# Causal latent attention, recurrent gated feed-forward and gated delta-rule layer

A Trainium2 kernel in Tile, and a series of changes to it. Each change is traced through the code, then its result is given.

`attention` walks 16 units of four heads: in `quad`, TensorE scores one unit's rows for their maxima while it scores the previous unit transposed for the exponentials, and `values` follows two steps behind. Each head's scores go to a PSUM tile of their own from the seven slots of tag `s`; ScalarE takes the exponentials and VectorE the maxima. `feed_and_delta` weaves recurrent gate groups with feed-forward results, then runs a step loop that carries the chunks of the delta rule, the normalisation of later blocks and the start of the second feed-forward pass. The arrays `k.x1`, `k.x2` and `k.x3` pass results between stages through DRAM, and `k.xnT` holds transposed normalised inputs in SBUF. Both parts issue their work in code order under `tc.manual_schedule()`, and Tile supplies semaphores and slots for the accesses in that order.

## The inputs

The reference program's inputs, by name, type and shape:

~~~text
L0_attn_a_x: float32 [4, 1024, 256]
L0_attn_a_W_dq: float32 [128, 256]
L0_attn_a_W_uq: float32 [256, 128]
L0_attn_a_W_dkv: float32 [128, 256]
L0_attn_a_W_uk: float32 [256, 128]
L0_attn_a_W_uv: float32 [256, 128]
L0_attn_a_W_o: float32 [256, 256]
L0_attn_b_conv_w: float32 [256, 4]
L0_attn_b_Wq: float32 [256, 128]
L0_attn_b_Wk: float32 [256, 128]
L0_attn_b_Wv: float32 [256, 256]
L0_attn_b_Wb: float32 [256, 4]
L0_attn_b_Wg: float32 [256, 256]
L0_attn_b_norm_w: float32 [64]
L0_attn_b_Wo: float32 [256, 256]
L0_ffn_wf: float32 [256, 256]
L0_ffn_uf: float32 [256, 256]
L0_ffn_bf: float32 [256]
L0_ffn_wi: float32 [256, 256]
L0_ffn_ui: float32 [256, 256]
L0_ffn_bi: float32 [256]
L0_ffn_wc: float32 [256, 256]
L0_ffn_uc: float32 [256, 256]
L0_ffn_bc: float32 [256]
L0_ffn_wo: float32 [256, 256]
L0_ffn_uo: float32 [256, 256]
L0_ffn_bo: float32 [256]
L0_ffn_in_c: float32 [256]
~~~

## The kernel

This version passes the check below. Parts that the changes do not touch are left out, as marked.

~~~python
import math
from contextlib import ExitStack
import concourse.bass as bass
import concourse.tile as tile
from concourse import mybir
from concourse.bass import ds
from concourse.masks import make_identity
from concourse._compat import with_exitstack
F32 = mybir.dt.float32
BF16 = mybir.dt.bfloat16
AF = mybir.ActivationFunctionType
ALU = mybir.AluOpType
AX = mybir.AxisListType
PSUM = bass.MemoryType.PSUM
P = 128
B, T, C = 4, 1024, 256
KC = C // P
TT = 32
NTL = T // TT
EPS = 1e-5
NEG = -1e30
NH, HS = 16, 16
QL = KVL = 128
H, DK, DV = 4, 32, 64
class Ctx:
    pass
def attention(k, w, x):
    nc, tc = k.nc, k.tc
    NT = T // P
    NG = NH // 4
    NU = B * NG
    ROW = HS
    STEPS = [
# ... lines 34 to 37 left out
    with ExitStack() as es:
        wp = es.enter_context(tc.tile_pool(name="a_w", bufs=1))
        big = es.enter_context(tc.tile_pool(name="a_big", bufs=1))
        sm = es.enter_context(tc.tile_pool(name="a_sm", bufs=2))
        dr = es.enter_context(tc.tile_pool(name="a_dram", bufs=2, space=bass.MemoryType.DRAM))
        pys = es.enter_context(tc.tile_pool(name="a_psy", bufs=1, space=PSUM))
        pss = es.enter_context(tc.tile_pool(name="a_pss", bufs=7, space=PSUM))
        batches = [Ctx() for _ in range(B)]
        units = [Ctx() for _ in range(NU)]
        for i, u in enumerate(units):
            u.b, u.g = divmod(i, NG)
        def load(b):
            bt = batches[b]
            bt.xn = {}
            bt.xa = big.tile([P, NT, C], F32, tag="xa", name="xa", bufs=3)
            for q in range(2):
                nc.sync.dma_start(
                    out=bt.xa[:, ds(4 * q, 4), :],
                    in_=x[b, ds(q * 512, 512), :].rearrange("(n p) d -> p n d", p=P),
                )
        load(0)
        wdqT = wp.tile([P, KC, QL], F32, name="wdqT")
        wdkvT = wp.tile([P, KC, KVL], F32, name="wdkvT")
        nc.scalar.dma_start(out=wdkvT, in_=w["W_dkvT"].rearrange("(k p) m -> p k m", p=P))
        nc.scalar.dma_start(out=wdqT, in_=w["W_dqT"].rearrange("(k p) m -> p k m", p=P))
        wq = wp.tile([P, C], F32, name="wq")
        wk = wp.tile([P, C], F32, name="wk")
        ve = wp.tile([P, C], F32, name="ve")
        mask = wp.tile([P, 512], F32, name="mask")
        nc.gpsimd.memset(mask, 0.0)
        nc.gpsimd.affine_select(
            out=mask[:, 384:], in_=mask[:, 384:], compare_op=ALU.is_ge, fill=NEG, base=0,
            pattern=[[-1, P]], channel_multiplier=1,
        )
        identb = wp.tile([P, P], BF16, name="identb")
        nc.vector.tensor_copy(identb, k.ident)
        mb = wp.tile([P, P], BF16, name="mb")
        nc.gpsimd.memset(mb, 0.0)
        nc.gpsimd.affine_select(
            out=mb, in_=mb, compare_op=ALU.is_ge, fill=NEG, base=0,
            pattern=[[1, P]], channel_multiplier=-1,
        )
        kbuf = [wp.tile([P, T], F32, name=f"k{i}") for i in range(3)]
        qbuf = [wp.tile([P, T], F32, name=f"q{i}") for i in range(3)]
        for i, t in enumerate(kbuf + qbuf):
            (nc.vector if i % 2 else nc.gpsimd).memset(t, 0.0)
        vb = [wp.tile([P, NT, NH, 32], F32, name=f"vb{i}") for i in range(2)]
        for t in vb:
            nc.gpsimd.memset(t, 0.0)
            nc.gpsimd.memset(t[:, :, :, ROW : ROW + 1], 1.0)
        prep = sm.tile([P, 4, 512], F32, tag="p", name="prep", bufs=3).rearrange("p j t -> p (j t)")
        wdq = prep[:, 0:C]
        wuq, wuk, wuv = (
# ... lines 91 to 94 left out
        neg = sm.tile([P, 4, 512], F32, tag="p", name="neg", bufs=3).rearrange("p j t -> p (j t)")
# ... lines 96 to 102 left out
        for t in kbuf:
            nc.sync.dma_start(out=t[ds(ROW, 4, step=32), :], in_=neg)
        ps = pss.tile([P, KC, P], F32, tag="s", name="ps_wq")
        for kc in range(KC):
            nc.tensor.transpose(ps[:, kc, :], wuq[:, kc, :], k.ident)
        nc.scalar.activation(wq, ps.rearrange("p k m -> p (k m)"), AF.Copy, scale=1.0 / math.sqrt(HS))
        ps = pss.tile([P, KVL], F32, tag="s", name="ps_p1")
# ... lines 110 to 112 left out
        ps = pss.tile([P, C], F32, tag="s", name="ps_ke")
        nc.tensor.matmul(ps, p1, wdq, start=True, stop=True)
        nc.vector.tensor_copy(wk, ps)
        ps = pss.tile([P, C], F32, tag="s", name="ps_ve")
# ... lines 117 to 119 left out
        def stats(b, c):
            bt = batches[b]
            st = sm.tile([P, 2, 6], F32, tag="stats", name="stats")
            mv = sm.tile([P, 2, 2], F32, tag="mv", name="mv")
            rs = sm.tile([P, 2], F32, tag="rs", name="rs")
# ... lines 125 to 130 left out
            for i in range(2):
                xn = sm.tile([P, C], F32, tag="xn", name="xn", bufs=4)
# ... lines 133 to 136 left out
        def turn(b, c, after=False):
            bt = batches[b]
            if c == 0 and not after:
                bt.xnT = big.tile([P, KC, NT, P], F32, tag="xnT", name="xnT")
            ps = pss.tile([P, KC, 2, P], F32, tag="s", name="ps_ln")
# ... lines 142 to 150 left out
        def latent(b, n, name, wt):
            bt = batches[b]
            if n == 0:
                setattr(bt, name, big.tile([P, T], F32, tag=name, name=name))
            ps = pss.tile([P, 512], F32, tag="s", name="ps_lat")
            for kc in range(KC):
                nc.tensor.matmul(
                    ps, wt[:, kc, :], bt.xnT[:, kc, ds(4 * n, 4), :].rearrange("p n t -> p (n t)"),
                    start=kc == 0, stop=kc == KC - 1,
                )
            nc.scalar.copy(getattr(bt, name)[:, ds(n * 512, 512)], ps)
        def vals(b, j):
            bt = batches[b]
            ps = pss.tile([P, 2, C], F32, tag="s", name="ps_v")
            for i in range(2):
                nc.tensor.matmul(ps[:, i, :], bt.ckv[:, ds((j + i) * P, P)], ve, start=True, stop=True)
            nc.scalar.copy(
                vb[b % 2][:, ds(j, 2), :, 0:HS], ps.rearrange("p n (h d) -> p n h d", d=HS)
            )
        def feature(b, mc, n, name, wt, src):
            bt = batches[b]
            if mc == n == 0:
                setattr(bt, name, big.tile([P, KC, T], F32, tag=name, name=name))
            ps = pss.tile([P, 512], F32, tag="s", name="ps_f")
            nc.tensor.matmul(
                ps, wt[:, ds(mc * P, P)], getattr(bt, src)[:, ds(n * 512, 512)], start=True, stop=True
            )
            nc.scalar.copy(getattr(bt, name)[:, mc, ds(n * 512, 512)], ps)
        def heads(i):
# ... lines 180 to 184 left out
            for dst, src in ((u.k, bt.kall), (u.q, bt.qall)):
                for j in range(4):
# ... lines 187 to 189 left out
                    )
        def normed(b, after=False):
            out = [lambda c=c: stats(b, c) for c in range(0, NT, 2)]
            for i, c in enumerate(range(0, NT, 2)):
                out.insert(min(2 * i + 2, len(out)), lambda c=c: turn(b, c, after))
            return out
# ... lines 196 to 208 left out
        def first_cells(g):
            f = k.f
            ps = pss.tile([P, KC], F32, tag="s", name="ps_z0")
# ... lines 212 to 219 left out
            else:
                nc.vector.tensor_tensor(f["z" + g], ps, f["b" + g], ALU.add)
        def rows(j):
            return ds(32 * j, 32)
        def quad(i, s):
            first = units[i + 1] if i + 1 < NU else None
            second = units[i] if i >= 0 else None
            qt, c0, n, half, kt = STEPS[s]
            if second is not None:
                p = sm.tile([P, 4, 512], F32, tag="p", name="p", bufs=3)
                second.p[s] = p
                q0 = 512 - n
            if first is not None and s == 0:
                first.m = sm.tile([P, 2, 4, 4], F32, tag="m", name="m")
                first.m0 = sm.tile([P, 4, 4], F32, tag="m0", name="m0")
            kinds = []
            if first is None or second is None:
                kinds.append([(first is not None, j) for j in range(4)])
            else:
                kinds += [[(False, 2), (True, 0), (False, 3), (True, 1)]]
                kinds += [[(False, 0), (True, 2), (False, 1), (True, 3)]]
            def make(kind):
                tiles = []
                diag = kt >= 4 * half
                for one, j in kind:
                    ps = pss.tile([P, 512], F32, tag="s", name="ps_s1" if one else "ps_s2")
                    tiles.append(ps)
                    if diag and not one:
                        nc.tensor.matmul(ps[:, :P], identb, mb, start=True, stop=True)
                for (one, j), ps in zip(kind, tiles):
                    if one:
                        nc.tensor.matmul(
                            ps[:, :n], first.q[rows(j), ds(qt * P, P)], first.k[rows(j), ds(c0, n)],
                            start=True, stop=True,
                        )
                    else:
                        nc.tensor.matmul(
                            ps[:, :n], second.k[rows(j), ds(kt * P, P)],
                            second.q[rows(j), ds(half * 512 + q0, n)], start=not diag, stop=True,
                            skip_group_check=diag,
                        )
                for (one, j), ps in zip(kind, tiles):
                    if not one:
                        nc.scalar.activation(p[:, j, q0:], ps[:, :n], AF.Exp)
                        continue
                    if c0 + n == (qt + 1) * P:
                        junk = sm.tile([P, 512], BF16, tag="junk", name="junk")
                        nc.vector.tensor_tensor_reduce(
                            out=junk[:, :n], in0=ps[:, :n], in1=mask[:, 512 - n :], scale=1.0,
                            scalar=-3e38 if qt < 4 else first.m0[:, j, qt - 4 : qt - 3],
                            op0=ALU.add, op1=ALU.max, accum_out=first.m[:, qt // 4, j, qt % 4 : qt % 4 + 1],
                        )
                    else:
                        nc.vector.tensor_reduce(
                            first.m0[:, j, qt - 4 : qt - 3], ps[:, :n], AX.X, ALU.max
                        )
            make(kinds[0])
            yield
            for kind in kinds[1:]:
                make(kind)
            yield
        def greatest(i, half):
            u = units[i]
            ps = pss.tile([16, P], F32, tag="s", name="ps_m")
            nc.tensor.transpose(ps, u.m[:, half].rearrange("p j q -> p (j q)"), k.ident)
            mT = sm.tile([16, P], F32, tag="mT", name="mT")
            nc.scalar.copy(mT, ps)
            d = dr.tile([16, P], F32, tag="md", name="md")
            nc.sync.dma_start(out=d, in_=mT)
            nc.sync.dma_start(
                out=u.q[ds(ROW, 4, step=32), ds(half * 512, 512)],
                in_=d.rearrange("(j q) t -> j (q t)", j=4),
            )
        def values(i, s):
            u = units[i]
            _, _, n, half, kt = STEPS[s]
            q0 = 512 - n
            last = kt == 4 * half + 3
            if kt == 0:
                u.y = pys.tile([P, 512], F32, tag="y", name="ps_y")
            for j in range(4):
                nc.tensor.matmul(
                    u.y[ds(32 * j, 32), q0:], vb[u.b % 2][:, kt, 4 * u.g + j, :], u.p[s][:, j, q0:],
                    start=kt == 0, stop=last,
                )
            if last:
                u.ys = sm.tile([P, 512], F32, tag="ys", name="ys")
                nc.scalar.copy(u.ys, u.y)
        def weighed(i, half):
            u = units[i]
            xa = batches[u.b].xa
            pt = pss.tile([P, 4, 4, 32], F32, tag="s", name="ps_yT")
# ... lines 312 to 315 left out
            rec = sm.tile([P, 4, 4], F32, tag="rec", name="rec")
            nc.vector.reciprocal(rec, pt[:, :, :, ROW])
            yt = sm.tile([P, 4, 4, HS], F32, tag="yt", name="yt")
# ... lines 319 to 328 left out
        LAG = 2
        with tc.manual_schedule():
# ... lines 331 to 338 left out
            for i in range(-1, NU):
                if i >= 0 and i % NG == 0 and i // NG + 1 < B:
                    rest += of_batch(i // NG + 1)
                if i > NG and i % NG == 1:
                    late = normed(i // NG - 1, True)
                    early = rest[: (len(rest) + 1) // 2] if i // NG + 1 < B else rest
                    rest = rest[len(early) :]
                    mixed = [(j / len(late), f) for j, f in enumerate(late)]
                    mixed += [((j + 0.5) / len(early), f) for j, f in enumerate(early)]
                    rest = [f for _, f in sorted(mixed, key=lambda a: a[0])] + rest
                if i == NG + 1:
                    rest.append(k.scale_ffn)
                    rest += [lambda g=g: first_cells(g) for g in "fic"]
                left = NG - 1 - i % NG if i >= 0 else 1
                share = -(-len(rest) // left) if left > 0 else len(rest)
                places = [[] for _ in range(24)]
                for a, f in enumerate(rest[:share]):
                    places[2 + a * 21 // max(share, 1)].append(f)
                rest = rest[share:]
                if i + 1 < NU:
                    places[10].append(lambda i=i: greatest(i + 1, 0))
                if 0 <= i < NU - 2:
                    places[18 if i % NG == 2 else 4].append(lambda i=i: heads(i + 2))
                if i >= 0:
                    units[i].p = {}
                    places[0].insert(0, lambda i=i: greatest(i, 1))
                    places[13].insert(0, lambda i=i: weighed(i, 0))
                if i >= 1:
                    places[5].insert(0, lambda i=i: weighed(i - 1, 1))
                for s in range(12):
                    run = quad(i, s)
                    next(run)
                    for f in places[2 * s]:
                        f()
                    at = i * 12 + s - LAG
                    if at >= 0:
                        values(*divmod(at, 12))
                    next(run)
                    for f in places[2 * s + 1]:
                        f()
                if i == 1:
                    k.load_ffn()
# ... lines 381 to 385 left out
def feed_and_delta(k, w, out):
    nc, tc, f = k.nc, k.tc, k.f
    GT = 8
    SUB = 7
    LAG = GT + SUB + 3
    W = TT + 1
    with ExitStack() as es:
        wp = es.enter_context(tc.tile_pool(name="d_w", bufs=1))
        hp = es.enter_context(tc.tile_pool(name="d_h", bufs=6))
        big = es.enter_context(tc.tile_pool(name="d_big", bufs=1))
        sm = es.enter_context(tc.tile_pool(name="d_sm", bufs=1))
        kp = es.enter_context(tc.tile_pool(name="d_keep", bufs=LAG))
        io = es.enter_context(tc.tile_pool(name="d_io", bufs=2))
        gp = es.enter_context(tc.tile_pool(name="d_g", bufs=6))
        cp = es.enter_context(tc.tile_pool(name="d_cell", bufs=4))
        dr = es.enter_context(tc.tile_pool(name="d_dram", bufs=2, space=bass.MemoryType.DRAM))
        pps = es.enter_context(tc.tile_pool(name="d_ps", bufs=2, space=PSUM))
        pzu = es.enter_context(tc.tile_pool(name="d_psz", bufs=1, space=PSUM))
        poo = es.enter_context(tc.tile_pool(name="d_pso", bufs=1, space=PSUM))
        pq = es.enter_context(tc.tile_pool(name="d_ps4", bufs=1, space=PSUM))
        wa = wp.tile([P, KC, 2 * P + H], F32, name="wa")
        wv = wp.tile([P, KC, C], F32, name="wv")
        wg = wp.tile([P, KC, C], F32, name="wg")
        wo = wp.tile([P, KC, C], F32, name="wo")
        cw = wp.tile([P, KC, 4], F32, name="cw")
        normw = wp.tile([P, 1], F32, name="normw")
# ... lines 412 to 419 left out
        half = wp.tile([P, H], F32, name="half")
        nc.gpsimd.memset(half, 0.5)
        mp = wp.tile([P, B, TT], F32, name="mp")
# ... lines 423 to 432 left out
        def clear():
            for i in range(3):
                inv.append(cp.tile([P, H, P], F32, tag="cell", name="inv"))
                nc.gpsimd.memset(inv[i], 0.0)
        sbd = wp.tile([P, B, C], F32, name="sbd")
        nc.gpsimd.memset(sbd, 0.0)
        hist = wp.tile([P, KC, B, 3], F32, name="hist")
        nc.gpsimd.memset(hist, 0.0)
        BT = 4
        BL = BT * TT
# ... lines 443 to 445 left out
        def enter(n):
            bl = blocks[n]
            bl.x = io.tile([P, BT, C], F32, tag="xb", name="xb", bufs=1)
            for b in range(B):
                nc.sync.dma_start(
                    out=bl.x[ds(b * TT, TT)],
                    in_=k.x2[b, ds(n * BL, BL), :].rearrange("(c t) d -> t c d", t=TT),
                )
        def stats(o, i):
            st = sm.tile([P, 2, 6], F32, tag="stats", name="stats")
            o.mv = sm.tile([P, 2, 2], F32, tag="mv", name="mv", bufs=2)
            for j in range(2):
                nc.vector.bn_stats(st[:, j, :], o.x[:, 2 * i + j, :])
                nc.vector.bn_aggr(o.mv[:, j, :], st[:, j, :])
        def spread(o):
            rs = o.rs = sm.tile([P, 2, 2], F32, tag="rs", name="rs")
            nc.gpsimd.tensor_scalar(rs[:, :, 0], o.mv[:, :, 1], EPS, None, ALU.add)
            nc.gpsimd.tensor_tensor(rs[:, :, 0], rs[:, :, 0], k.mhalf[:, 0:2], ALU.pow)
            nc.gpsimd.tensor_tensor(rs[:, :, 1], o.mv[:, :, 0], rs[:, :, 0], ALU.mult)
            nc.gpsimd.tensor_scalar(rs[:, :, 1], rs[:, :, 1], -1.0, None, ALU.mult)
        def norm(o, i):
            o.xn = []
            for j in range(2):
                xn = sm.tile([P, C], F32, tag="xn", name="xn", bufs=2)
                nc.scalar.activation(
                    xn, o.x[:, 2 * i + j, :], AF.Identity, bias=o.rs[:, j, 1:2], scale=o.rs[:, j, 0:1]
                )
                o.xn.append(xn)
        def padded(n):
            bl = blocks[n]
            bl.xp = big.tile([P, KC, B, 3 + BL], F32, tag="xp", name="xp")
            nc.gpsimd.tensor_copy(bl.xp[:, :, :, 0:3], hist)
        def norm_T(n, i):
            bl = blocks[n]
            ps = pps.tile([P, KC, B, 2, TT], F32, tag="ps1", name="ps_ln")
            for j in range(2):
                for kc in range(KC):
                    nc.tensor.transpose(ps[:, kc, :, j, :], bl.xn[j][:, ds(kc * P, P)], k.ident)
            nc.scalar.copy(
                bl.xp[:, :, :, ds(3 + 2 * i * TT, 2 * TT)], ps.rearrange("p k b c t -> p k b (c t)")
            )
            if i == 1:
                nc.gpsimd.tensor_copy(hist, bl.xp[:, :, :, BL:])
        def tap(n, kc):
            bl = blocks[n]
            if kc == 0:
                bl.h = hp.tile([P, KC, BT, B, TT], F32, tag="h", name="h")
            if kc == 0:
                bl.ch = []
            bl.ch.append(gp.tile([P, B, BL], F32, tag="g", name="ch"))
            nc.scalar.activation(bl.ch[kc], bl.xp[:, kc, :, 0:BL], AF.Copy, scale=cw[:, kc, 0:1])
        def conv(n, kc):
            bl = blocks[n]
            for i in range(1, 4):
                nc.vector.scalar_tensor_tensor(
                    bl.ch[kc], bl.xp[:, kc, :, ds(i, BL)], cw[:, kc, i : i + 1], bl.ch[kc], ALU.mult, ALU.add
                )
        def silu(n, kc):
            bl = blocks[n]
            nc.scalar.activation(
                bl.h[:, kc].rearrange("p c b t -> p b c t"),
                bl.ch[kc].rearrange("p b (c t) -> p b c t", t=TT), AF.Silu,
            )
        def hT(c, kc):
            return blocks[c // BT].h[:, kc, c % BT].rearrange("p b t -> p (b t)")
        def project(dst, c, wt):
            for kc in range(KC):
                nc.tensor.matmul(dst, hT(c, kc), wt[:, kc, :], start=kc == 0, stop=kc == KC - 1)
        def keys(c):
            r = tiles[c]
            pa = pps.tile([P, 2 * P + H], F32, tag="ps1", name="ps_kq")
            project(pa, c, wa)
            r.k = kp.tile([P, P], F32, tag="k", name="k", bufs=LAG + 1)
            r.q = sm.tile([P, P + H], F32, tag="q", name="q", bufs=2)
            nc.scalar.copy(r.k, pa[:, 0:P])
            nc.scalar.copy(r.q, pa[:, P:])
            r.sq = sm.tile([P, 2 * H, DK], F32, tag="sq", name="sq")
            sq = r.sq.rearrange("p h d -> p (h d)")
            nc.scalar.activation(sq[:, 0:P], r.k, AF.Square)
            nc.scalar.activation(sq[:, P:], r.q[:, 0:P], AF.Square)
        def lengths(c):
            r = tiles[c]
            rn = sm.tile([P, 2 * H], F32, tag="rn", name="rn")
# ... lines 529 to 536 left out
            r.nq = kp.tile([P, H], F32, tag="nq", name="nq", bufs=LAG + 1)
            nc.gpsimd.tensor_scalar(r.nq, rn[:, H:], EPS, None, ALU.mult)
        def vals(c):
            r = tiles[c]
            pv = pps.tile([P, C], F32, tag="ps1", name="ps_v")
            project(pv, c, wv)
            r.v = sm.tile([P, C], F32, tag="v", name="v", bufs=2)
            nc.scalar.copy(r.v, pv)
        def turn(c):
            r = tiles[c]
            pt = pps.tile([P, 2, P], F32, tag="ps1", name="ps_T")
            nc.tensor.transpose(pt[:, 0, :], r.k, k.ident)
            nc.tensor.transpose(pt[:, 1, :], r.q[:, 0:P], k.ident)
            r.kv = kp.tile([P, 4 * P], F32, tag="kv", name="kv")
            r.T = r.kv[:, 0 : 2 * P].rearrange("p (a t) -> p a t", a=2)
            nc.scalar.copy(r.T, pt)
        def products(c):
            r, g = tiles[c], groups[c // GT]
            ps = pq.tile([P, H, 512], F32, tag="ps4", name="ps_a")
# ... lines 556 to 558 left out
            if c % GT == 0:
                g.a = dr.tile([GT, B, H, TT, W], F32, tag="ad", name="ad")
            at = gp.tile([P, H, B, W], F32, tag="g", name="at")
# ... lines 562 to 571 left out
        def scores(t):
            r = tiles[t]
            ps = pq.tile([P, H, 512], F32, tag="ps4", name="ps_p")
# ... lines 575 to 577 left out
            r.pm = sm.tile([P, H, P], F32, tag="pm", name="pm")
# ... lines 579 to 582 left out
        def fetch(g):
            g.m = big.tile([P, TT, W], F32, tag="m", name="m")
            nc.sync.dma_start(out=g.m, in_=g.a.rearrange("c b h j i -> (c b h) j i"))
        def substitution(g):
            m = g.m
            g.c = sm.tile([P, 2, TT], F32, tag="gc", name="gc")
# ... lines 589 to 597 left out
            yield 1400
            def finish(c0, n):
                cols = m[:, :, ds(c0, n)]
                nc.gpsimd.tensor_tensor(
                    cols, cols, g.c[:, 0].unsqueeze(2).broadcast_to([P, TT, n]), ALU.mult
                )
                nc.gpsimd.affine_select(
                    out=cols, in_=cols, compare_op=ALU.is_ge, fill=0.0, base=c0,
                    pattern=[[-1, TT], [1, n]], channel_multiplier=0,
                )
                nc.gpsimd.tensor_copy(diag[:, ds(c0, n)], g.c[:, 0, ds(c0, n)])
            for j in range(1, TT - 1):
                n = TT - 1 - j
                t = sm.tile([P, 256], F32, tag="mt", name="mt", bufs=2)
# ... lines 612 to 623 left out
            g.d = dr.tile([GT, B, H, TT, TT], F32, tag="md", name="md")
            nc.sync.dma_start(out=g.d.rearrange("c b h j i -> (c b h) j i"), in_=m[:, :, 0:TT])
            yield 0
        TOTAL = 1400 + sum(2 * j * (TT - 1 - j) + 200 for j in range(1, TT - 1))
# ... lines 628 to 640 left out
        def place(c):
            r, g = tiles[c], groups[c // GT]
            r.inv = inv[c % len(inv)]
            for b in range(B):
                nc.sync.dma_start(
                    out=r.inv[ds(b * TT, TT), :, ds(b * TT, TT)],
                    in_=g.d[c % GT, b].rearrange("h j i -> j h i"),
                )
        def from_state(t):
            r = tiles[t]
            r.po = poo.tile([P, C], F32, tag="o", name="ps_o")
# ... lines 652 to 654 left out
            pz = pzu.tile([P, C], F32, tag="zu", name="ps_z")
            for a, dst in ((0, pz), (1, r.po)):
# ... lines 657 to 662 left out
                if a == 0:
                    z = sm.tile([P, C], F32, tag="z", name="z")
                    nc.vector.tensor_tensor(z, r.z, pz, ALU.subtract)
                    r.z = z
        def solve(t):
            r = tiles[t]
            pu = pzu.tile([P, C], F32, tag="zu", name="ps_u")
            for h in range(H):
                cols = ds(h * DV, DV)
                nc.tensor.matmul(pu[:, cols], r.inv[:, h, :], r.z[:, cols], start=True, stop=True)
            r.u = sm.tile([P, C], F32, tag="u", name="u")
            nc.scalar.copy(r.u, pu)
        def state(t):
# ... lines 676 to 678 left out
            pd = pq.tile([P, B, 512], F32, tag="ps4", name="ps_d")
# ... lines 680 to 687 left out
        def gate(t):
            r = tiles[t]
            pg = pps.tile([P, C], F32, tag="ps1", name="ps_g")
            project(pg, t, wg)
            r.gs = sm.tile([P, C], F32, tag="gs", name="gs", bufs=2)
            nc.scalar.activation(r.gs, pg, AF.Silu)
        def within(t):
            r = tiles[t]
            for h in range(H):
                cols = ds(h * DV, DV)
                nc.tensor.matmul(
                    r.po[:, cols], r.pm[:, h, :], r.u[:, cols], start=t == 0, stop=True,
                    skip_group_check=True,
                )
            r.osq = sm.tile([P, H, DV], F32, tag="osq", name="osq")
            nc.scalar.activation(r.osq.rearrange("p h d -> p (h d)"), r.po, AF.Square)
        def scale(t):
            r = tiles[t]
            r.og = sm.tile([P, H, DV], F32, tag="og", name="og", bufs=2)
            nc.vector.tensor_tensor(r.og.rearrange("p h d -> p (h d)"), r.po, r.gs, ALU.mult)
            ms = sm.tile([P, H], F32, tag="ms", name="ms")
            nc.vector.tensor_reduce(ms, r.osq, AX.X, ALU.add)
            nc.gpsimd.tensor_scalar(ms, ms, 1.0 / DV, None, ALU.mult)
            nc.gpsimd.tensor_tensor(ms, ms, r.nq, ALU.add)
            nc.gpsimd.tensor_tensor(ms, ms, k.mhalf[:, 0:H], ALU.pow)
            nc.gpsimd.tensor_tensor(r.og, r.og, ms.unsqueeze(2).broadcast_to([P, H, DV]), ALU.mult)
        def turn_out(t):
            r = tiles[t]
            pt = pps.tile([P, KC, P], F32, tag="ps1", name="ps_oT")
            for kc in range(KC):
                nc.tensor.transpose(pt[:, kc, :], r.og[:, ds(2 * kc, 2), :], k.ident)
            r.oT = sm.tile([P, KC, P], F32, tag="oT", name="oT")
            nc.scalar.copy(r.oT, pt)
        def regain(n):
            bl = blocks[n]
            bl.r = io.tile([P, BT, C], F32, tag="xr", name="xr")
            for b in range(B):
                nc.sync.dma_start(
                    out=bl.r[ds(b * TT, TT)],
                    in_=k.x2[b, ds(n * BL, BL), :].rearrange("(c t) d -> t c d", t=TT),
                )
        def result(t):
            r, bl = tiles[t], blocks[t // BT]
            pf = pps.tile([P, C], F32, tag="ps1", name="ps_f")
            for kc in range(KC):
                nc.tensor.matmul(pf, r.oT[:, kc, :], wo[:, kc, :], start=kc == 0, stop=kc == KC - 1)
            y = sm.tile([P, C], F32, tag="f", name="f", bufs=2)
# ... lines 735 to 745 left out
        e = wp.tile([P, NTL // BT // 2, C], F32, name="e")
        def half_gates(n, banks, cellp):
# ... lines 748 to 750 left out
            def flush():
                now, cells.late = cells.late, []
                for a in now:
                    a()
            def begin(t, m, j):
# ... lines 756 to 760 left out
                ps = cells.ps[j] = pool.tile([P, 512], F32, tag=tag, name="ps_gate")
# ... lines 762 to 768 left out
            def end(t, m, j):
                flush()
                for kc in range(KC):
                    nc.tensor.matmul(
                        cells.ps[j], f["u" + "fic"[j]][:, kc, ds(m * P, P)], cellp.get(of[t - 1], kc),
                        start=False, stop=kc == KC - 1,
                    )
                cells.late.append(lambda: act(t, m, j))
            def act(t, m, j):
                bias = f[("z" if t == 0 else "b") + "fic"[j]]
                a = gp.tile([P, 512], F32, tag="g", name="gate")
                nc.scalar.activation(
                    a, cells.ps[j], AF.Tanh, bias=bias[:, m : m + 1], scale=0.5 if j < 2 else 1.0
                )
                cells.act.append(a)
                if j == 2:
                    acts = cells.act
                    cells.late.append(lambda: combine(t, m, acts))
# ... lines 787 to 813 left out
        class OfRing:
            def new(self, new, m):
                new.append(cp.tile([P, 512], F32, tag="cell", name="cell"))
                return new[m]
            def get(self, cur, m):
                return cur[m]
        class OfBlocks:
            def new(self, new, m):
                if m == 0:
                    new.append(hp.tile([P, KC, BT, B, TT], F32, tag="h", name="cell"))
                return self.get(new, m)
            def get(self, cur, m):
                return cur[0][:, m].rearrange("p c b t -> p (c b t)")
        of_ring, of_blocks = OfRing(), OfBlocks()
        steps_banks = [(pzu, "zu"), (poo, "o")]
        def extra(q, cellp, new):
            ps = pps.tile([P, C], F32, tag="ps1", name="ps_e")
            for kc in range(KC):
                nc.tensor.matmul(
                    ps, cellp.get(new, kc)[:, ds(q % 4 * P, P)], f["uo"][:, kc, :], start=kc == 0,
                    stop=kc == KC - 1,
                )
            nc.vector.tensor_tensor(e[:, q % 4, :], ps, f["bo"], ALU.add)
        posns = [Ctx() for _ in range(NTL // BT)]
        def residual(q, x, name):
            posns[q].x = io.tile([P, B, C], F32, tag="xi", name=name)
            nc.sync.dma_start(out=posns[q].x, in_=x[:, ds(q * P, P), :].rearrange("b p d -> p b d"))
        def fed(q, b, to, bank=(pps, "ps1")):
            x = posns[q].x
            ps = bank[0].tile([P, C], F32, tag=bank[1], name="ps_h")
            for kc in range(KC):
                nc.tensor.matmul(
                    ps, k.xnT[:, kc, b, ds(q * P, P)], f["wo"][:, kc, :], start=kc == 0, stop=kc == KC - 1
                )
            h = sm.tile([P, C], F32, tag="hh", name="hh", bufs=2)
            nc.vector.tensor_tensor(h, ps, e[:, q % 4, :], ALU.add)
            nc.scalar.activation(h, h, AF.Tanh)
            nc.gpsimd.tensor_tensor(x[:, b, :], x[:, b, :], h, ALU.add)
            if b == B - 1:
                nc.sync.dma_start(out=to[:, ds(q * P, P), :].rearrange("b p d -> p b d"), in_=x)
        def turned(o, dst):
            ps = pps.tile([P, KC, 2, P], F32, tag="ps1", name="ps_ln")
            for j in range(2):
                for kc in range(KC):
                    nc.tensor.transpose(ps[:, kc, j, :], o.xn[j][:, ds(kc * P, P)], k.ident)
            nc.scalar.copy(dst, ps)
        def woven(groups, shadows):
            done = 0
            for i, g in enumerate(groups):
                g()
                upto = len(shadows) * (i + 1) // len(groups)
                for a in shadows[done:upto]:
                    a()
                done = upto
            for a in shadows[done:]:
                a()
        def last_norms():
            o = Ctx()
            def get(n):
                o.x = io.tile([P, 4, C], F32, tag="xi", name="xl")
                nc.sync.dma_start(
                    out=o.x, in_=k.x1[B - 1, ds(n * 512, 512), :].rearrange("(n p) d -> p n d", p=P)
                )
            parts = []
            for n in range(2):
                parts.append(lambda n=n: get(n))
                for i in range(2):
                    at = n * 512 + i * 2 * P
                    parts.append(lambda i=i: (stats(o, i), spread(o)))
                    parts.append(lambda i=i: norm(o, i))
                    parts.append(lambda at=at: turned(
                        o, k.xnT[:, :, B - 1, ds(at, 2 * P)].rearrange("p k (n t) -> p k n t", n=2)
                    ))
            return parts
        def second_norm(q, i):
            return [
                lambda: stats(posns[q], i), lambda: spread(posns[q]), lambda: norm(posns[q], i),
                lambda: turned(posns[q], k.xnT[:, :, ds(2 * i, 2), ds(q * P, P)]),
            ]
        with tc.manual_schedule():
            NQ = NTL // BT
# ... lines 895 to 897 left out
            LEAD = 12
            shadows = [lambda q=q: extra(q, of_ring, new) for q in range(NQ // 2)]
            for q in range(2):
                shadows.append(lambda q=q: residual(q, k.x1, "x1"))
                shadows += [lambda q=q, b=b: fed(q, b, k.x2) for b in range(B)]
                if q == 0:
                    shadows.append(lambda: enter(0))
            for i in range(2):
                shadows.append(lambda i=i: stats(blocks[0], i))
                shadows.append(lambda i=i: (spread(blocks[0]), norm(blocks[0], i)))
                if i == 0:
                    shadows.append(lambda: padded(0))
                shadows.append(lambda i=i: norm_T(0, i))
            shadows.append(lambda: enter(1))
            for kc in range(KC):
                shadows.append(lambda kc=kc: (tap(0, kc), conv(0, kc)))
            for kc in range(KC):
                shadows.append(lambda kc=kc: silu(0, kc))
            shadows.append(lambda: stats(blocks[1], 0))
            woven(gates[:LEAD], shadows)
            gates = gates[LEAD:]
            GATES = 8
            places = {}
            for j, a in enumerate(gates):
                places.setdefault(j * GATES // len(gates), []).append(a)
            feed = {}
            for q in range(2, NQ):
                for b in range(B):
                    if q == 2:
                        s = b // 2
                    elif q == 3:
                        s = 2 + b
                    elif q == 4:
                        s = GATES + b // 2
                    else:
                        s = BT * (q - 5) + GATES + 2 + b
                    feed.setdefault(s, []).append((q, b))
            later = {}
            for q in range(NQ):
                for i in range(2):
                    s = max(NTL + 2 * q + i, BT * q + LAG + 8 + i)
                    if s < NTL + LAG + 1:
                        later[s] = (q, i)
            SECOND = max(s for s, (q, i) in later.items() if q == 3) + 1
            for s in range(NTL + LAG + 1):
                c = s if s < NTL else None
                c1 = s - 1 if 0 <= s - 1 < NTL else None
                t = s - LAG if 0 <= s - LAG < NTL else None
                t1 = s - LAG - 1 if 0 <= s - LAG - 1 < NTL else None
                tn = s - LAG + 1 if 0 <= s - LAG + 1 < NTL else None
                n, i = s // BT + 1, s % BT
                normed = n < len(blocks) and i < 2
                convolved = n < len(blocks) and i >= 2
                fill = places.get(s, [])
                if s == SECOND:
                    gates = half_gates(0, [(pps, "ps1")], of_blocks)
                if s >= SECOND:
                    fill, gates = gates[:3], gates[3:]
                def gate_part():
                    if fill:
                        fill.pop(0)()
                feeding = feed.get(s, [])
                bank = steps_banks[s % 2] if GATES <= s < LAG - 1 else (pps, "ps1")
                second = second_norm(*later[s]) if s in later else None
                soon, early = later.get(s + 1), later.get(s + 3)
                if (s - 1) % GT == 0 and 0 < (s - 1) // GT <= len(groups):
                    fetch(groups[(s - 1) // GT - 1])
                if tn is not None:
                    place(tn)
                if t is not None and t % BT == 0:
                    regain(t // BT)
                for q, b in feeding:
                    if b == 0:
                        residual(q, k.x1, "x1")
                if t is not None:
                    from_state(t)
                    scores(t)
                if normed:
                    spread(blocks[n])
                if second is not None:
                    second[1]()
                if c1 is not None:
                    turn(c1)
                    lengths(c1)
# ... lines 982 to 1028 left out
                if normed:
                    norm_T(n, i)
                if i == 2 and n + 1 < len(blocks):
                    enter(n + 1)
                if second is not None:
                    second[3]()
                if soon is not None:
                    second_norm(*soon)[0]()
                if convolved:
                    silu(n, i - 2)
                if i == 3 and n + 1 < len(blocks):
                    stats(blocks[n + 1], 0)
            rest = [(q, i) for q in range(NQ) for i in range(2) if (q, i) not in later.values()]
            shadows = []
            for q, i in rest:
                if i == 0 and q not in [a for a, _ in later.values()]:
                    shadows.append(lambda q=q: residual(q, k.x3, "x3"))
                shadows += second_norm(q, i)
            woven(gates, shadows)
            new = cells.new
            shadows = [lambda q=q: extra(q, of_blocks, new) for q in range(NQ // 2)]
            for q in range(NQ // 2):
                shadows.append(lambda q=q: residual(q, k.x3, "x3"))
                shadows += [lambda q=q, b=b: fed(q, b, out) for b in range(B)]
            woven(half_gates(1, steps_banks, of_blocks), shadows)
            new = cells.new
            for q in range(NQ // 2, NQ):
                extra(q, of_blocks, new)
            for q in range(NQ // 2, NQ):
                residual(q, k.x3, "x3")
                for b in range(B):
                    fed(q, b, out)
@with_exitstack
def model_kernel(ctx, tc, w, out):
    nc = tc.nc
    k = Ctx()
    k.nc, k.tc = nc, tc
    const = ctx.enter_context(tc.tile_pool(name="const", bufs=1))
    dram = ctx.enter_context(tc.tile_pool(name="dram", bufs=1, space=bass.MemoryType.DRAM))
    k.ident = const.tile([P, P], F32, name="ident")
    make_identity(nc, k.ident)
    k.mhalf = const.tile([P, 8], F32, name="mhalf")
    nc.gpsimd.memset(k.mhalf, -0.5)
    k.xnT = const.tile([P, KC, B, T], F32, name="xnT")
    k.x1, k.x2, k.x3 = (dram.tile([B, T, C], F32, name=f"x{i}") for i in (1, 2, 3))
    f = k.f = {}
    for g in "fico":
        for a in "wu":
            f[a + g] = const.tile([P, KC, C], F32, name=f"ffn_{a}{g}")
    for n in ("bf", "bi", "bc", "in_c", "zf", "zi", "zc"):
        f[n] = const.tile([P, KC], F32, name=f"ffn_{n}")
    f["bo"] = const.tile([P, C], F32, name="ffn_bo")
    def load_ffn():
        for g in "fico":
            for a in "wu":
                nc.sync.dma_start(out=f[a + g], in_=w[f"{a}{g}T"].rearrange("(k p) m -> p k m", p=P))
        for n in ("bf", "bi", "bc", "in_c"):
            nc.sync.dma_start(out=f[n], in_=w[n].rearrange("(k p) -> p k", p=P))
        nc.sync.dma_start(out=f["bo"], in_=w["bo"].partition_broadcast(P))
    def scale_ffn():
        for g in "fico":
            nc.gpsimd.tensor_scalar(f["u" + g], f["u" + g], 0.5, None, ALU.mult)
        for n in ("bf", "bi"):
            nc.gpsimd.tensor_scalar(f[n], f[n], 0.5, None, ALU.mult)
    k.load_ffn, k.scale_ffn = load_ffn, scale_ffn
    attention(k, w, w["x"])
    feed_and_delta(k, w, out)
_INS = [
# ... lines 1097 to 1126 left out
def kernel(**inputs):
# ... lines 1128 to 1134 left out
    for name, of, transposed in _INS:
# ... lines 1136 to 1138 left out
        args[name] = nc.dram_tensor(
            f"in_{name}_dram", a.shape, _mybir.dt.from_np(a.dtype), kind="ExternalInput"
        ).ap()
    out = nc.dram_tensor("out_0_dram", (B, T, C), F32, kind="ExternalOutput").ap()
# ... lines 1143 to 1147 left out
~~~

## The check

Each version is built for the chip and then run in the instruction-level simulator with its race detector on. The run must end, and the outputs must be finite and agree with the reference within bounds. A version can fail by a data race (a PSUM bank conflict among them), a semaphore race, a deadlock, NaN or inf, wrong values, a read of memory that it has not written, or a refusal by the build. The simulator fills memory that was never written with NaN and refuses most reads of bytes that still belong to an earlier tile. Tile gives a tile its slot at its first write; tiles of one tag take their slots in the order in which the code first writes them, while other ready work may be reordered; a deadlock over slots is found when the kernel is built.

## Change 1, to the kernel above

~~~diff
--- before.py
+++ after.py
@@ -865,8 +865,6 @@
                 for a in shadows[done:upto]:
                     a()
                 done = upto
-            for a in shadows[done:]:
-                a()
         def last_norms():
             o = Ctx()
             def get(n):
@@ -923,10 +921,8 @@
             feed = {}
             for q in range(2, NQ):
                 for b in range(B):
-                    if q == 2:
-                        s = b // 2
-                    elif q == 3:
-                        s = 2 + b
+                    if q < 4:
+                        s = BT * (q - 2) + b
                     elif q == 4:
                         s = GATES + b // 2
                     else:
@@ -952,7 +948,7 @@
                 if s == SECOND:
                     gates = half_gates(0, [(pps, "ps1")], of_blocks)
                 if s >= SECOND:
-                    fill, gates = gates[:3], gates[3:]
+                    fill, gates = gates[:4], gates[4:]
                 def gate_part():
                     if fill:
                         fill.pop(0)()
~~~

The change removes `woven`'s closing loop over leftover shadows, spreads the `fed` calls for `q` 2 and 3 one per step, and takes four gates per step from `SECOND` on. Two things are to be checked: whether every entry of `gates[:4]` is popped from `fill` by a `gate_part()` call in its step, and whether `gates` is non-empty at each `woven` call that has shadows to run.

`gate_part` pops one entry of `fill` per call, and its call sites are not printed. `later` puts `q == 3` at steps 38 and 39, so `SECOND` is 40 and `gates[:4]` alters nothing before step 40. In `woven` the last pass has `upto` equal to `len(shadows)`, so the removed loop had work only for an empty `groups`; the call ahead of the step loop passes `gates[:LEAD]`.

What decides comes at step 2. With `s = BT * (q - 2) + b`, the `fed` calls of block 2 fall at steps 0, 1, 2 and 3. `fed` stores its tile only under `if b == B - 1:`, so rows 256 to 383 are stored at step 3. At step 2, `n` is 1 and `i` is 2, so `enter(n + 1)` reads `k.x2[b, ds(n * BL, BL), :]` for block 2: those same rows.

The read is issued before the write, so nothing can make it wait for the data. It fetches DRAM that was never written, which is NaN. Block 3 repeats the fault, read at step 6 and stored at step 7, but step 2 comes first.

Verdict: it produces NaN or inf.

Result: the version produced NaN or inf.

~~~text
NonfiniteError: x2_69 has 32768 nan elements, 100%
~~~

## Change 2, to the kernel above

~~~diff
--- before.py
+++ after.py
@@ -70,7 +70,7 @@
             pattern=[[-1, P]], channel_multiplier=1,
         )
         identb = wp.tile([P, P], BF16, name="identb")
-        nc.vector.tensor_copy(identb, k.ident)
+        nc.scalar.copy(identb, k.ident)
         mb = wp.tile([P, P], BF16, name="mb")
         nc.gpsimd.memset(mb, 0.0)
         nc.gpsimd.affine_select(
@@ -82,9 +82,10 @@
         for i, t in enumerate(kbuf + qbuf):
             (nc.vector if i % 2 else nc.gpsimd).memset(t, 0.0)
         vb = [wp.tile([P, NT, NH, 32], F32, name=f"vb{i}") for i in range(2)]
-        for t in vb:
-            nc.gpsimd.memset(t, 0.0)
-            nc.gpsimd.memset(t[:, :, :, ROW : ROW + 1], 1.0)
+        def clear_values():
+            for t in vb:
+                nc.gpsimd.memset(t, 0.0)
+                nc.gpsimd.memset(t[:, :, :, ROW : ROW + 1], 1.0)
         prep = sm.tile([P, 4, 512], F32, tag="p", name="prep", bufs=3).rearrange("p j t -> p (j t)")
         wdq = prep[:, 0:C]
         wuq, wuk, wuv = (
~~~

The change copies `k.ident` into `identb` on ScalarE instead of VectorE and moves the memsets of the two `vb` tiles into a function, `clear_values`. Two things are to be checked: whether `identb` holds the exact bf16 identity before the mask matmuls read it, and whether the columns of `vb` from `ROW` on, which `vals` does not write, are set before `values` reads them.

`k.ident` holds only 0 and 1, and both are exact in bf16. `nc.scalar.copy(identb, k.ident)` applies no scale or bias, and it stands in code before the matmuls `nc.tensor.matmul(ps[:, :P], identb, mb, start=True, stop=True)`, so Tile makes TensorE wait for it. The engine changes and the contents of `identb` do not.

Each `vb` tile is `[P, NT, NH, 32]`. `vals` writes `vb[b % 2][:, ds(j, 2), :, 0:HS]`, which is columns 0 to 15 of each head. Columns 16 to 31 were set by the two memsets: zeros, with 1.0 at `ROW` = 16. Those memsets now stand inside `def clear_values():`, and the diff adds no call to it, so they never run.

The first `values` call, for unit 0 at step 0, takes `vb[u.b % 2][:, kt, 4 * u.g + j, :]` as the stationary operand, all 32 columns of `vb[0]`. Sixteen of them were never written, so the read is refused. A chip would be harmed too: column `ROW` supplies the sum of weights that `nc.vector.reciprocal(rec, pt[:, :, :, ROW])` inverts.

Verdict: it reads memory that it has not written, or goes out of bounds.

Result: the version read memory that it had not written, or went out of bounds.

~~~text
RuntimeError: Attempt to read data for sbuf tensor vb0_138 (id: 40) accessed memory that's partially uninitialized
~~~

## Change 3, to the kernel above

~~~diff
--- before.py
+++ after.py
@@ -851,6 +851,44 @@
             nc.gpsimd.tensor_tensor(x[:, b, :], x[:, b, :], h, ALU.add)
             if b == B - 1:
                 nc.sync.dma_start(out=to[:, ds(q * P, P), :].rearrange("b p d -> p b d"), in_=x)
+        def ahead(q, i):
+            p = posns[q]
+            x = kp.tile([P, 2, C], F32, tag="kv", name="xe")
+            nc.sync.dma_start(
+                out=x, in_=k.x3[ds(2 * i, 2), ds(q * P, P), :].rearrange("b p d -> p b d")
+            )
+            h = kp.tile([P, 2, C], F32, tag="kv", name="he")
+            for j in range(2):
+                ps = pps.tile([P, C], F32, tag="ps1", name="ps_h")
+                for kc in range(KC):
+                    nc.tensor.matmul(
+                        ps, k.xnT[:, kc, 2 * i + j, ds(q * P, P)], f["wo"][:, kc, :], start=kc == 0,
+                        stop=kc == KC - 1,
+                    )
+                nc.vector.tensor_tensor(h[:, j, :], ps, f["bo"], ALU.add)
+            p.ahead = getattr(p, "ahead", []) + [(x, h)]
+        def last_results(new):
+            due = []
+            def add(q, i, x, h):
+                (nc.gpsimd if i == 0 else nc.vector).tensor_tensor(x, x, h, ALU.add)
+                nc.sync.dma_start(
+                    out=out[ds(2 * i, 2), ds(q * P, P), :].rearrange("b p d -> p b d"), in_=x
+                )
+            for q in range(NTL // BT // 2, NTL // BT):
+                ps = pps.tile([P, C], F32, tag="ps1", name="ps_e")
+                for kc in range(KC):
+                    nc.tensor.matmul(
+                        ps, of_blocks.get(new, kc)[:, ds(q % 4 * P, P)], f["uo"][:, kc, :],
+                        start=kc == 0, stop=kc == KC - 1,
+                    )
+                for i, (x, h) in enumerate(posns[q].ahead):
+                    nc.vector.tensor_tensor(h, h, ps.unsqueeze(1).broadcast_to([P, 2, C]), ALU.add)
+                    nc.scalar.activation(h, h, AF.Tanh)
+                while due:
+                    add(*due.pop(0))
+                due += [(q, i, x, h) for i, (x, h) in enumerate(posns[q].ahead)]
+            for a in due:
+                add(*a)
         def turned(o, dst):
             ps = pps.tile([P, KC, 2, P], F32, tag="ps1", name="ps_ln")
             for j in range(2):
@@ -1050,14 +1088,10 @@
             for q in range(NQ // 2):
                 shadows.append(lambda q=q: residual(q, k.x3, "x3"))
                 shadows += [lambda q=q, b=b: fed(q, b, out) for b in range(B)]
+            for q in range(NQ // 2, NQ):
+                shadows += [lambda q=q, i=i: ahead(q, i) for i in range(2)]
             woven(half_gates(1, steps_banks, of_blocks), shadows)
-            new = cells.new
-            for q in range(NQ // 2, NQ):
-                extra(q, of_blocks, new)
-            for q in range(NQ // 2, NQ):
-                residual(q, k.x3, "x3")
-                for b in range(B):
-                    fed(q, b, out)
+            last_results(cells.new)
 @with_exitstack
 def model_kernel(ctx, tc, w, out):
     nc = tc.nc
~~~

The change computes the output projections of the last four position blocks early, in `ahead`, and finishes them in `last_results` with the second half's cells. Two things are to be checked: whether the `xe` and `he` tiles held until `last_results` fit the slots of tag `kv`, and whether `k.x3` and `k.xnT` hold their final values for those blocks when `ahead` reads them.

`kp` has `bufs=LAG`, and `LAG` is 8 + 7 + 3 = 18. A `kv` tile is `4 * P` = 512 floats per partition, and `xe` and `he` are 2 x 256 = 512, so the slot size stays. `ahead` runs for `q` 4 to 7 and `i` 0 and 1: eight calls, 16 tiles held until `last_results`. The earlier `kv` tiles belong to the chunks of the step loop, which ends in code before the first `ahead`. Sixteen tiles fit 18 slots, so no held tile waits on another.

The step loop ends at step 50, where `t1` is 31, the last chunk. After it, the printed `fed` calls write only `out`, so `k.x3` is final. `later` covers every `(q, i)` but (6, 1), (7, 0) and (7, 1); `rest` runs these in `woven(gates, shadows)`, before the last `woven`. Every `turned` write to `k.xnT` therefore precedes `ahead`, and Tile orders the reads after it. The sum of `ps`, `f["bo"]` and `ps_e`, then `AF.Tanh`, then `x`, is what `extra` and `fed` formed.

Verdict: it passes the check.

Result: the version passed the check.

## Change 4, on top of change 3

~~~diff
--- before.py
+++ after.py
@@ -76,6 +76,12 @@
         nc.gpsimd.affine_select(
             out=mb, in_=mb, compare_op=ALU.is_ge, fill=NEG, base=0,
             pattern=[[1, P]], channel_multiplier=-1,
+        )
+        ma = wp.tile([P, P], BF16, name="ma")
+        nc.gpsimd.memset(ma, 0.0)
+        nc.gpsimd.affine_select(
+            out=ma, in_=ma, compare_op=ALU.is_ge, fill=NEG, base=0,
+            pattern=[[-1, P]], channel_multiplier=1,
         )
         kbuf = [wp.tile([P, T], F32, name=f"k{i}") for i in range(3)]
         qbuf = [wp.tile([P, T], F32, name=f"q{i}") for i in range(3)]
@@ -273,6 +279,43 @@
                         nc.vector.tensor_reduce(
                             first.m0[:, j, qt - 4 : qt - 3], ps[:, :n], AX.X, ALU.max
                         )
+            def blocks():
+                ps1 = ps2 = None
+                if second is not None:
+                    ps2 = pss.tile([P, 4, P], F32, tag="s", name="ps_s2")
+                    nc.tensor.matmul(
+                        ps2, identb, mb.unsqueeze(1).broadcast_to([P, 4, P]), start=True, stop=True
+                    )
+                if first is not None:
+                    ps1 = pss.tile([P, 4, P], F32, tag="s", name="ps_s1")
+                    nc.tensor.matmul(
+                        ps1, identb, ma.unsqueeze(1).broadcast_to([P, 4, P]), start=True, stop=True
+                    )
+                for j in range(4):
+                    if second is not None:
+                        nc.tensor.matmul(
+                            ps2[:, j, :], second.k[rows(j), ds(kt * P, P)],
+                            second.q[rows(j), ds(half * 512 + q0, P)], start=False, stop=True,
+                            skip_group_check=True,
+                        )
+                for j in range(4):
+                    if first is not None:
+                        nc.tensor.matmul(
+                            ps1[:, j, :], first.q[rows(j), ds(qt * P, P)], first.k[rows(j), ds(c0, P)],
+                            start=False, stop=True, skip_group_check=True,
+                        )
+                if second is not None:
+                    nc.scalar.activation(p[:, :, q0:], ps2, AF.Exp)
+                if first is not None:
+                    m = first.m[:, qt // 4, :, qt % 4]
+                    nc.vector.tensor_reduce(m, ps1, AX.X, ALU.max)
+                    if qt >= 4:
+                        nc.vector.tensor_tensor(m, m, first.m0[:, :, qt - 4], ALU.max)
+            if n == P:
+                blocks()
+                yield
+                yield
+                return
             make(kinds[0])
             yield
             for kind in kinds[1:]:
@@ -374,7 +417,7 @@
                     if at >= 0:
                         values(*divmod(at, 12))
                     next(run)
-                    for f in places[2 * s + 1]:
+                    for f in places[2 * s] + places[2 * s + 1]:
                         f()
                 if i == 1:
                     k.load_ffn()
~~~

The change handles steps with `n == P` in `blocks`, one PSUM tile for four heads, and adds `places[2 * s]` to the list run after the second `next(run)`. Two things are to be checked: whether each head's matmul into `ps1` or `ps2` adds to the mask written there first, and whether each function in `places` runs exactly once.

In `blocks`, the mask matmul writes the whole of `ps1` with `start=True`, so its written bits are set and a `start=False` matmul adds to the mask. `ps1` is `[P, 4, P]` fp32, 2 KiB per partition, one bank. The loop over `j` then issues four matmuls whose stationary operands are `first.q[rows(j), ds(qt * P, P)]`, 32 rows from partition 0, 32, 64 and 96. The Trainium skill's PSUM page forbids different row tiles in one bank at the same time.

Only `nc.vector.tensor_reduce(m, ps1, AX.X, ALU.max)` reads `ps1`, after the whole loop, so TensorE waits on nothing between heads 0 and 1. Their order of issue does not keep row tiles from running together. In the pass `i = -1` only `first` exists, so `ps1` is where the unordered pair is met.

The loop `for f in places[2 * s]:` before `values` stays, and the last loop now also takes `places[2 * s]`. Every function at an even place runs twice, a second fault. Any wrong values it leaves are compared only after the run; the collision stops it during the first pass.

Verdict: it fails with a data race.

Result: the version failed with a data race.

~~~text
PsumBankConflict: PSUM bank conflict (core 0): PE WRITE(ps_s1_370) and the earlier PE WRITE(ps_s1_370) both use PSUM bank 3, partitions 0-31, and nothing orders them: the earlier instruction is PE instruction #54 and engine PE is only synchronized with PE instructions through #45. PSUM collision: two Tensor Engine matmuls from different row tiles (stationary operands at SBUF partitions 0 and 32, tiling mode 32x128) write the same PSUM bank quadrant (partitions 0-127 and 0-127) without ordering. The PE array runs different row tiles of one tiling mode concurrently; on trn2 this is NRT error 1004 (PSUM_COLLISION) at 4 or more fp32 columns per matmul and silently wrong sums at 1-2 columns. Order the two with a semaphore wait, or put them on different banks. (neuron-cc's scheduler fences such pairs, in a pass concourse does not run; Tile serializes the accesses to each PSUM bank.)
[cut]
~~~
